# A change to a kernel

A Trainium2 kernel in Tile for eight cores. Each change is traced through the code before it is run; then its result is given, and at the end why.

## The inputs

From the reference program:

~~~python
kernel_name = 'mk_macaron_d1_jaxref_r8_2dfe1f'
_drawn_inputs = setup_float32
def setup_float32(seed: int=0):
    np.random.seed(seed)
    _w = jnp.asarray
    def _L0_attn_setup():
        import jax, jax.numpy as jnp
        import numpy as np
        HEADS = 16
        DIM_HEAD = 64
        SEG = 64
        THETA = 10000.0
        NEG_INF = -1e+30
        def _rotate_half(t):
            t2 = t.reshape(*t.shape[:-1], t.shape[-1] // 2, 2)
            return jnp.stack((-t2[..., 1], t2[..., 0]), axis=-1).reshape(t.shape)
        key = jax.random.key(0)
        ks = jax.random.split(key, 4)
        b, n, d = (2, 512, 128)
        dim_inner = HEADS * DIM_HEAD
        seq = jax.random.normal(ks[0], (b, n, d), dtype=jnp.float32)
        g_norm = jnp.ones((d,), dtype=jnp.float32)
        W_qkv = jax.random.normal(ks[1], (d, 3 * dim_inner), dtype=jnp.float32) * d ** (-0.5)
        W_out = jax.random.normal(ks[2], (dim_inner, d), dtype=jnp.float32) * dim_inner ** (-0.5)
        pm = jax.random.normal(ks[3], (2, HEADS, 16, DIM_HEAD), dtype=jnp.float32) * 0.02
        return {'seq': seq, 'g_norm': g_norm, 'W_qkv': W_qkv, 'W_out': W_out, 'pm': pm}
    _L0_attn_in = _L0_attn_setup()
    def _L0_ffn_setup():
        import jax, jax.numpy as jnp
        import numpy as np
        D_MODEL = 128
        N_EXPERTS = 8
        TOP_K = 2
        HIDDEN = 4 * D_MODEL
        key = jax.random.key(0)
        ks = jax.random.split(key, 6)
        B, S = (2, 256)
        x = jax.random.normal(ks[0], (B, S, D_MODEL), dtype=jnp.float32)
        shared_w1 = jax.random.normal(ks[1], (HIDDEN, D_MODEL), dtype=jnp.float32) * 0.02
        shared_w2 = jax.random.normal(ks[2], (D_MODEL, HIDDEN), dtype=jnp.float32) * 0.02
        experts_w1 = jax.random.normal(ks[3], (N_EXPERTS, HIDDEN, D_MODEL), dtype=jnp.float32) * 0.02
        experts_w2 = jax.random.normal(ks[4], (N_EXPERTS, D_MODEL, HIDDEN), dtype=jnp.float32) * 0.02
        gate_w = jax.random.normal(ks[5], (N_EXPERTS, D_MODEL), dtype=jnp.float32) * 0.02
        return {'x': x, 'shared_w1': shared_w1, 'shared_w2': shared_w2, 'experts_w1': experts_w1, 'experts_w2': experts_w2, 'gate_w': gate_w}
    _L0_ffn_in = _L0_ffn_setup()
    _d = {'L0_attn_seq': _L0_attn_in['seq'], 'L0_attn_g_norm': _L0_attn_in['g_norm'], 'L0_attn_W_qkv': _L0_attn_in['W_qkv'], 'L0_attn_W_out': _L0_attn_in['W_out'], 'L0_attn_pm': _L0_attn_in['pm'], 'L0_ffn_shared_w1': _L0_ffn_in['shared_w1'], 'L0_ffn_shared_w2': _L0_ffn_in['shared_w2'], 'L0_ffn_experts_w1': _L0_ffn_in['experts_w1'], 'L0_ffn_experts_w2': _L0_ffn_in['experts_w2'], 'L0_ffn_gate_w': _L0_ffn_in['gate_w']}
    _x0 = _d['L0_attn_seq']
    _d['L0_attn_seq'] = jax.random.normal(jax.random.fold_in(jax.random.key(0), 1), (8, 256, 128), dtype=_x0.dtype)
    del _x0
    return _d
def setup_float32(seed=0):
    import zlib
    import numpy as np
    out = dict(_drawn_inputs(seed))
    spreads = {'L0_attn_g_norm': (1.0, 0.2)}
    factors = {'L0_attn_pm': 31.897}
    for name, (base, spread) in spreads.items():
        noise = np.random.default_rng([zlib.crc32(name.encode()), seed]).standard_normal(out[name].shape)
        drawn = base * np.exp(spread * noise) if base else spread * noise
        out[name] = jnp.asarray(drawn.astype(out[name].dtype))
    for name, factor in factors.items():
        out[name] = (out[name] * factor).astype(out[name].dtype)
    return out
def setup_inputs():
    return {k: jnp.asarray(v).astype(jnp.bfloat16) for k, v in setup_float32(0).items()}
~~~

## The kernel

This version passes the check below. Lines that stand in the diff are not repeated here, as marked.

~~~python
import numpy as np
import ml_dtypes
import concourse.bass as bass
import concourse.tile as tile
from concourse import mybir
BF = mybir.dt.bfloat16
F32 = mybir.dt.float32
AF = mybir.ActivationFunctionType
OP = mybir.AluOpType
AX = mybir.AxisListType
NEG = -1.0e30
# ... lines 12 to 17 stand in the diff
def _consts():
    p = np.arange(128)
    c = p % 32
    t = np.arange(256)
# ... lines 22 to 51 stand in the diff
        o += a.shape[1]
    arr = np.concatenate([a for _, a in parts], axis=1).astype(ml_dtypes.bfloat16)
    return arr, off
def kernel(tc, ins, outs):
    nc = tc.nc
    with tc.tile_pool(name="w", bufs=1) as wp, tc.tile_pool(name="sb", bufs=1) as sb, \
            tc.tile_pool(name="wk", bufs=2) as wk, tc.psum_pool(name="ps", bufs=2) as pp:
# ... lines 59 to 75 stand in the diff
        a, b = off[n]
        return cst[rows, a:b]
    ident = C("ident")
    w1T, w2T = [], []
    sw1 = wp.tile([128, 1, 512], BF, name="sw1")
    nc.sync.dma_start_transpose(out=sw1[:], in_=ins["L0_ffn_shared_w1"][:, :])
    sw2 = wp.tile([128, 4, 128], BF, name="sw2")
# ... lines 83 to 88 stand in the diff
        b = wp.tile([128, 4, 256], BF, name=f"w2_{q}")
        nc.sync.dma_start_transpose(out=b[:], in_=w2d[q * 256:(q + 1) * 256, :])
# ... lines 91 to 113 stand in the diff
        mv.append(a)
# ... lines 115 to 172 stand in the diff
            nc.vector.tensor_copy(dst, tp[:])
        else:
# ... lines 175 to 192 stand in the diff
        nc.vector.tensor_tensor(s[:, 2:3], s[:, 1:2], p[:], OP.mult)
# ... lines 194 to 345 stand in the diff
~~~

## The check

Each version is built for the chip and then run in the instruction-level simulator with its race detector on. The run must end, and the outputs must be finite and agree with the reference within bounds. A version can fail by a data race, a semaphore race, a deadlock, NaN or inf, wrong values, a read of memory that it has not written, or a refusal by the build. The simulator fills memory that was never written with NaN and refuses most reads of bytes that still belong to an earlier tile. Tile gives a tile its slot at its first write; tiles of one tag take their slots in the order in which the code first writes them, while other ready work may be reordered; a deadlock over slots is found when the kernel is built. The race detector takes semaphore waits and drains, with what follows from them, as order. Queue order serves between TensorE's matmuls and transposes, except in the row-tile case below; on another engine it does not order a compute instruction's write after an earlier compute instruction's read, whatever the distance. It also counts as data races, when nothing orders them, two engines on one PSUM bank and 32-partition quadrant, reads included; two matmuls from different row tiles of one tiling mode into one bank and quadrant; and two Pool instructions in which different Q7 cores both read or both write the same 16 partitions, the cores being counted from each operand's start partition. A wait on an engine's compute instruction covers its earlier compute instructions. Most reads of SBUF or PSUM bytes last written under another tensor's name are refused, padding included.

## Change 1, to the kernel above

~~~diff
--- before.py
+++ after.py
@@ -12,6 +12,7 @@
 BIG = 3.0e38
 EPS_LN = 1e-5
 EPS_RMS = float(np.finfo(np.float32).eps)
+NWARM = 20
 ALL = [list(range(8))]
 def input_shard_spec():
     return {"L0_attn_seq": (("core_a", "core_b", "hbm"), None, None)}
@@ -22,30 +23,29 @@
     inv = 1.0 / (np.float32(10000.0) ** (np.arange(0, 64, 2, dtype=np.float32) / np.float32(64)))
     ang = t[None, :].astype(np.float32) * inv[c][:, None]
     cos, sin = np.cos(ang), np.sin(ang)
-    ident = np.eye(128)
     i64 = np.arange(64)
     mask = np.where(i64[None, :] <= (p % 64)[:, None], 0.0, NEG)
     maskT = np.zeros((128, 64))
     maskT[64:] = np.where(i64[:, None] <= i64[None, :], 0.0, NEG)
-    lsel = np.zeros((128, 16, 2))
+    idd = np.concatenate([np.eye(64)] * 2)
+    lsel = np.zeros((128, 4, 2))
     psel = np.zeros((128, 2, 2, 8))
+    dlt = np.zeros((128, 4))
     for seg in range(2):
         for h4 in range(4):
             for g in range(4):
-                r = 32 * seg + h4 * 4 + g
-                lsel[r, h4 * 4 + g, seg] = -1.0
+                r = 16 * seg + h4 * 4 + g
+                lsel[r, h4, seg] = -1.0
                 psel[r, g // 2, seg, (g % 2) * 4 + h4] = -1.0
-    idd = np.zeros((128, 64))
-    idd[64:] = np.eye(64)
-    par = np.zeros((128, 2))
-    for r in range(128):
-        par[r, (r // 16) % 2] = 1.0
-    hm = np.zeros((128, 4))
+                dlt[r, g] = 1.0
+    hm = np.zeros((128, 8))
+    sm = np.zeros((128, 2))
     for r in range(128):
         hm[r, r // 32] = 1.0
-    parts = [("ident", ident), ("mask", mask), ("maskT", maskT), ("cos", cos), ("sin", sin),
-             ("lsel", lsel.reshape(128, -1)), ("psel", psel.reshape(128, -1)), ("idd", idd),
-             ("par", par), ("hm", hm)]
+        hm[r, 4 + (r // 16) % 4] = 1.0
+        sm[r, r // 64] = 1.0
+    parts = [("ident", np.eye(128)), ("hm", hm), ("mask", mask), ("maskT", maskT), ("cos", cos), ("sin", sin),
+             ("lsel", lsel.reshape(128, -1)), ("psel", psel.reshape(128, -1)), ("idd", idd), ("dlt", dlt), ("sm", sm)]
     off, o = {}, 0
     for n, a in parts:
         off[n] = (o, o + a.shape[1])
@@ -59,17 +59,17 @@
         _body(nc, tc, ins, outs, wp, sb, wk, pp)
 def _body(nc, tc, ins, outs, wp, sb, wk, pp):
     def hps():
-        return pp.tile([128, 2, 512], F32, name="hps", tag="h", bufs=2)
+        return pp.tile([128, 2, 512], F32, name="hps", tag="h", bufs=3)
     def yps(shape=(128, 512), dt=F32):
-        return pp.tile(list(shape), dt, name="yps", tag="y", bufs=4)
+        return pp.tile(list(shape), dt, name="yps", tag="y", bufs=2)
     arr, off = _consts()
+    NA = off["hm"][1]
     cd = nc.inline_tensor(arr, name="kconst")
-    xs = []
-    xin = ins["L0_attn_seq"][0].rearrange("(c p) d -> c p d", p=128)
+    xin = ins["L0_attn_seq"][0].rearrange("(c p) d -> p c d", p=128)
     xbf = sb.tile([128, 2, 128], BF, name="xbf")
-    nc.sync.dma_start(out=xbf[:], in_=xin.rearrange("c p d -> p c d"))
+    nc.sync.dma_start(out=xbf[:], in_=xin)
     cst = wp.tile([128, arr.shape[1]], BF, name="cst")
-    nc.scalar.dma_start(out=cst[:], in_=cd[:, :])
+    nc.scalar.dma_start(out=cst[:, 0:NA], in_=cd[:, 0:NA])
     gw = wp.tile([8, 128], BF, name="gw")
     nc.scalar.dma_start(out=gw[:], in_=ins["L0_ffn_gate_w"][:, :])
     def C(n, rows=slice(0, 128)):
@@ -83,6 +83,9 @@
     nc.sync.dma_start_transpose(out=sw2[:], in_=ins["L0_ffn_shared_w2"][:, :])
     w1d = ins["L0_ffn_experts_w1"].rearrange("e h d -> (e h) d")
     w2d = ins["L0_ffn_experts_w2"].rearrange("e d h -> (e d) h")
+    gn = wp.tile([128, 1], BF, name="gn")
+    pmk = wp.tile([16, 1024], BF, name="pmk")
+    pmv = wp.tile([128, 2, 64], BF, name="pmv")
     for q in range(4):
         a = wp.tile([128, 1, 1024], BF, name=f"w1_{q}")
         nc.sync.dma_start_transpose(out=a[:], in_=w1d[q * 1024:(q + 1) * 1024, :])
@@ -91,23 +94,31 @@
         for r in range(2):
             w1T.append(lambda c, a=a, r=r: a[:, 0, r * 512 + c * 128: r * 512 + c * 128 + 128])
             w2T.append(lambda c, b=b, r=r: b[:, c, r * 128:(r + 1) * 128])
+        if q == 1:
+            nc.sync.dma_start(out=pmk[:].rearrange("p (h d) -> p h d", d=64), in_=ins["L0_attn_pm"][0].rearrange("h p d -> p h d"))
+            nc.sync.dma_start(out=cst[:, NA:], in_=cd[:, NA:])
+        if q == 2:
+            nc.sync.dma_start(out=pmv[:], in_=ins["L0_attn_pm"][1].rearrange("(k g) p d -> (g p) k d", k=2))
+            nc.sync.dma_start(out=gn[:], in_=ins["L0_attn_g_norm"].rearrange("(d o) -> d o", o=1))
     w1T.append(lambda c: sw1[:, 0, c * 128:(c + 1) * 128])
     w2T.append(lambda c: sw2[:, c, :])
     wq = wp.tile([128, 3072], BF, name="wq")
-    nc.scalar.dma_start(out=wq[:], in_=ins["L0_attn_W_qkv"][:, :])
+    nc.sync.dma_start(out=wq[:, 0:2048], in_=ins["L0_attn_W_qkv"][:, 0:2048])
+    nc.sync.dma_start(out=wq[:, 2048:3072], in_=ins["L0_attn_W_qkv"][:, 2048:3072])
     wo = wp.tile([128, 8, 128], BF, name="wo")
-    nc.scalar.dma_start(out=wo[:], in_=ins["L0_attn_W_out"].rearrange("(c p) d -> p c d", p=128))
-    gn = wp.tile([128, 1], BF, name="gn")
-    nc.gpsimd.dma_start(out=gn[:], in_=ins["L0_attn_g_norm"].rearrange("(d o) -> d o", o=1))
-    pmk = wp.tile([16, 1024], BF, name="pmk")
-    nc.gpsimd.dma_start(out=pmk[:].rearrange("p (h d) -> p h d", d=64), in_=ins["L0_attn_pm"][0].rearrange("h p d -> p h d"))
-    pmv = wp.tile([128, 2, 64], BF, name="pmv")
-    nc.gpsimd.dma_start(out=pmv[:], in_=ins["L0_attn_pm"][1].rearrange("(k g) p d -> (g p) k d", k=2))
-    mhalf = wp.tile([128, 2], F32, name="mhalf")
-    nc.gpsimd.memset(mhalf[:], -0.5)
+    nc.sync.dma_start(out=wo[:], in_=ins["L0_attn_W_out"].rearrange("(c p) d -> p c d", p=128))
+    warm = wp.tile([128, 256], BF, name="warm")
+    nc.vector.memset(warm[:], 0.0)
+    tiny = wp.tile([1, 8], F32, name="tiny")
+    nc.scalar.activation(tiny[:, 0:1], warm[0:1, 0:1], AF.Silu)
+    wps = yps()
+    for _ in range(NWARM):
+        nc.tensor.matmul(wps[:, 0:256], warm[:, 0:128], warm[:, :], start=True, stop=True)
     etile = wp.tile([128, 1], F32, name="etile")
     nc.gpsimd.memset(etile[:], float(np.e))
-    mv, lx = [], []
+    mhalf = wp.tile([128, 1], F32, name="mhalf")
+    nc.gpsimd.memset(mhalf[:], -0.5)
+    mv, lx, m2 = [], [], []
     for T in range(2):
         a = wp.tile([128, 8], F32, name=f"mv{T}")
         nc.gpsimd.memset(a[:], -BIG)
@@ -115,58 +126,23 @@
         b = wp.tile([128, 16], F32, name=f"lx{T}")
         nc.gpsimd.memset(b[:], -BIG)
         lx.append(b)
-    lsel = wp.tile([128, 16, 2, 64], BF, name="lsel")
-    nc.gpsimd.tensor_copy(lsel[0:64], C("lsel", slice(0, 64)).rearrange("p (a b) -> p a b", b=2).unsqueeze(3).to_broadcast([64, 16, 2, 64]))
-    nc.gpsimd.tensor_copy(lsel[64:128], C("idd", slice(64, 128)).unsqueeze(1).unsqueeze(1).to_broadcast([64, 16, 2, 64]))
-    psel = wp.tile([64, 2, 2, 8, 16], BF, name="psel")
-    nc.gpsimd.tensor_copy(psel[:].rearrange("p a b c d -> p (a b c) d"), C("psel", slice(0, 64)).unsqueeze(2).to_broadcast([64, 32, 16]))
-    hmf = wp.tile([128, 6], F32, name="hmf")
-    nc.gpsimd.tensor_copy(hmf[:, 0:4], C("hm"))
-    nc.gpsimd.tensor_copy(hmf[:, 4:6], C("par"))
-    pmvb = wp.tile([128, 2, 2, 65], BF, name="pmvb")
-    for x in range(2):
-        nc.gpsimd.tensor_scalar(pmvb[:, :, x, 0:64], pmv[:], scalar1=hmf[:, 4 + x:5 + x], scalar2=None, op0=OP.mult)
-        for k in range(2):
-            nc.gpsimd.tensor_copy(pmvb[:, k, x, 64:65], hmf[:, 4 + x:5 + x])
-    vaug, rt = [], []
-    for T in range(2):
-        v = wp.tile([128, 16, 65], BF, name=f"vaug{T}")
-        nc.gpsimd.memset(v[:, :, 64:65], 1.0)
-        vaug.append(v)
-        r = wp.tile([128, 64], BF, name=f"rt{T}")
-        nc.gpsimd.tensor_copy(r[64:128], C("maskT", slice(64, 128)))
-        rt.append(r)
     gps = yps()
     nc.tensor.matmul(gps[:, 0:8], gw[:, :], C("ident", slice(0, 8))[:, 0:8], start=True, stop=True)
     gwT = wp.tile([128, 8], BF, name="gwT")
     nc.vector.tensor_copy(gwT[:], gps[:, 0:8])
-    pps = yps()
-    for g in range(4):
-        for e in range(2):
-            nc.tensor.matmul(pps[:, (g * 2 + e) * 16:(g * 2 + e) * 16 + 16], pmk[:, g * 256 + e: (g + 1) * 256: 2],
-                             C("ident", slice(0, 16))[:, 0:16], start=True, stop=True)
-    pk = wp.tile([128, 4, 2, 16], BF, name="pk")
-    nc.vector.tensor_copy(pk[:].rearrange("p a b c -> p (a b c)"), pps[:, 0:128])
-    pkb = wp.tile([128, 4, 2, 4, 16], BF, name="pkb")
-    for h in range(4):
-        nc.gpsimd.tensor_scalar(pkb[:, :, :, h, :].rearrange("p a b c -> p (a b) c"), pk[:].rearrange("p a b c -> p (a b) c"),
-                                scalar1=hmf[:, h:h + 1], scalar2=None, op0=OP.mult)
-    def layernorm(xt, which):
+    def ln_stats(xt, eps):
         st = wk.tile([128, 6], F32, name="bnst", tag="bnst")
         nc.vector.bn_stats(st[:], xt)
         mvv = wk.tile([128, 2], F32, name="bnag", tag="bnag")
         nc.vector.bn_aggr(mvv[:], st[:])
-        vv = wk.tile([128, 1], F32, name="vv", tag="vv")
-        if which == "ffn":
-            nc.vector.tensor_scalar(vv[:], mvv[:, 1:2], scalar1=EPS_LN, scalar2=None, op0=OP.add)
-        else:
-            nc.vector.tensor_scalar(vv[:], mvv[:, 1:2], scalar1=1.0 + EPS_RMS, scalar2=EPS_RMS * EPS_LN, op0=OP.mult, op1=OP.add)
         rs = wk.tile([128, 1], F32, name="rs", tag="rs")
-        nc.gpsimd.tensor_tensor(rs[:], vv[:], mhalf[:, 0:1], OP.pow)
+        nc.vector.tensor_scalar(mvv[:, 1:2], mvv[:, 1:2], scalar1=eps, scalar2=None, op0=OP.add)
+        nc.gpsimd.tensor_tensor(rs[:], mvv[:, 1:2], mhalf[:], OP.pow)
+        return mvv, rs
+    def ln_to(dst, xt, eps, scale=None):
+        mvv, rs = ln_stats(xt, eps)
         xn = wk.tile([128, 128], BF, name="xn", tag="xn")
         nc.vector.tensor_scalar(xn[:], xt, scalar1=mvv[:, 0:1], scalar2=rs[:], op0=OP.subtract, op1=OP.mult)
-        return xn
-    def transpose_to(dst, xn, scale=None):
         tp = yps((128, 128), BF)
         nc.tensor.transpose(tp[:], xn[:], ident)
         if scale is None:
@@ -175,18 +151,20 @@
             nc.vector.tensor_scalar(dst, tp[:], scalar1=scale, scalar2=None, op0=OP.mult)
     def gating(xnT, T):
         lp = yps()
-        nc.tensor.matmul(lp[:, 0:8], xnT[:, T * 128:(T + 1) * 128], gwT[:], start=True, stop=True)
+        nc.tensor.matmul(lp[:, 0:8], xnT, gwT[:], start=True, stop=True)
         L = lx[T]
         nc.vector.tensor_copy(L[:, 0:8], lp[:, 0:8])
         m8 = wk.tile([128, 8], F32, name="m8", tag="m8")
         nc.vector.max(m8[:], L[:, 0:8])
-        nc.vector.tensor_copy(mv[T][:, 0:2], m8[:, 0:2])
-        L2 = wk.tile([128, 16], F32, name="L2", tag="L2")
-        nc.vector.match_replace(out=L2[:], in_to_replace=mv[T][:], in_values=L[:], imm_value=BIG)
         d = wk.tile([128, 1], F32, name="gd", tag="gd")
         nc.vector.tensor_tensor(d[:], m8[:, 1:2], m8[:, 0:1], OP.subtract)
         p = wk.tile([128, 1], F32, name="gp", tag="gp")
         nc.gpsimd.tensor_tensor(p[:], etile[:], d[:], OP.pow)
+        nc.vector.tensor_copy(mv[T][:, 0:2], m8[:, 0:2])
+        L2 = wk.tile([128, 16], F32, name="L2", tag="L2")
+        nc.vector.match_replace(out=L2[:], in_to_replace=mv[T][:], in_values=L[:], imm_value=BIG)
+        mk = wk.tile([128, 8], F32, name="mk", tag="mk")
+        nc.vector.tensor_scalar(mk[:], L2[:, 0:8], scalar1=1.0e38, scalar2=None, op0=OP.is_ge)
         s = wk.tile([128, 4], F32, name="gs", tag="gs")
         nc.vector.tensor_scalar(s[:, 0:1], p[:], scalar1=2.0, scalar2=2.0, op0=OP.mult, op1=OP.add)
         nc.vector.reciprocal(s[:, 1:2], s[:, 0:1])
@@ -194,152 +172,239 @@
         nc.vector.tensor_tensor(s[:, 3:4], s[:, 1:2], s[:, 2:3], OP.subtract)
         eq = wk.tile([128, 8], F32, name="eq", tag="eq")
         nc.vector.tensor_scalar(eq[:], L[:, 0:8], scalar1=m8[:, 0:1], scalar2=s[:, 3:4], op0=OP.is_equal, op1=OP.mult)
-        mk = wk.tile([128, 8], F32, name="mk", tag="mk")
-        nc.vector.tensor_scalar(mk[:], L2[:, 0:8], scalar1=1.0e38, scalar2=None, op0=OP.is_ge)
         gt = wk.tile([128, 8], F32, name=f"gt{T}", tag=f"gt{T}")
         nc.vector.scalar_tensor_tensor(gt[:], eq[:], s[:, 2:3], mk[:], op0=OP.add, op1=OP.mult)
         return gt
-    def ffn(xt, outt):
-        xnT = wk.tile([128, 256], BF, name="xnT", tag="xnT")
+    GROUPS = [(8,), (0, 1), (2, 3), (4, 5), (6, 7)]
+    def ffn_h(xnT, es):
+        hp = hps()
+        hv = hp[:].rearrange("p a (b t) -> p (a b) t", t=128)
+        for k, e in enumerate(es):
+            for c in range(4):
+                nc.tensor.matmul(hv[:, k * 4 + c, :], w1T[e](c), xnT, start=True, stop=True)
+        n = 4 * len(es)
+        hs = wk.tile([128, 8, 128], BF, name="hs", tag="hs", bufs=4)
+        nc.scalar.activation(hs[:, 0:n], hv[:, 0:n], AF.Silu)
+        return hs
+    def ffn_y(hs, es, gt, src, acc, last=None):
+        yp = yps()
+        for k, e in enumerate(es):
+            for c in range(4):
+                nc.tensor.matmul(yp[:, k * 128:(k + 1) * 128], hs[:, k * 4 + c, :], w2T[e](c), start=(k == 0 and c == 0),
+                                 stop=True, skip_group_check=True)
+        for k, e in enumerate(es):
+            a = src if e == 8 else acc
+            o = last if (last is not None and e == es[-1]) else acc
+            nc.vector.scalar_tensor_tensor(o, yp[:, k * 128:(k + 1) * 128], 0.5 if e == 8 else gt[:, e:e + 1], a, op0=OP.mult, op1=OP.add)
+    x1 = [sb.tile([128, 128], F32, name=f"x1_{T}") for T in range(2)]
+    xnT = [sb.tile([128, 128], BF, name=f"xnT_{T}") for T in range(2)]
+    for T in range(2):
+        ln_to(xnT[T][:], xbf[:, T, :], EPS_LN)
+    gts = [gating(xnT[T][:], T) for T in range(2)]
+    hlast = None
+    prev = []
+    for es in GROUPS:
+        cur = []
         for T in range(2):
-            xn = layernorm(xt[T], "ffn")
-            transpose_to(xnT[:, T * 128:(T + 1) * 128], xn)
-        gts = [gating(xnT, T) for T in range(2)]
-        for k, e in enumerate([8] + list(range(8))):
+            hs = ffn_h(xnT[T][:], es)
+            cur.append((hs, es, gts[T], xbf[:, T, :], x1[T][:]))
+            hlast = hs
+        for a in prev:
+            ffn_y(*a)
+        prev = cur
+    for a in prev:
+        ffn_y(*a)
+    nc.scalar.activation(tiny[:, 1:2], hlast[0:1, 7, 0:1], AF.Exp)
+    hmf = wp.tile([128, 8], F32, name="hmf")
+    nc.gpsimd.tensor_copy(hmf[:], C("hm"))
+    gnf = wp.tile([128, 1], F32, name="gnf")
+    nc.gpsimd.tensor_scalar(gnf[:], gn[:], scalar1=float((1.0 + EPS_RMS) ** -0.5), scalar2=None, op0=OP.mult)
+    pps = yps()
+    for g in range(4):
+        for e in range(2):
+            nc.tensor.matmul(pps[:, (g * 2 + e) * 16:(g * 2 + e) * 16 + 16], pmk[:, g * 256 + e: (g + 1) * 256: 2],
+                             C("ident", slice(0, 16))[:, 0:16], start=True, stop=True)
+    pk = wp.tile([128, 4, 2, 16], BF, name="pk")
+    nc.vector.tensor_copy(pk[:].rearrange("p a b c -> p (a b c)"), pps[:, 0:128])
+    QK = [wp.tile([128, 4, 4, 2, 80], BF, name=f"QK{T}") for T in range(2)]
+    for T in range(2):
+        for s in range(2):
+            nc.gpsimd.tensor_copy(QK[T][:, :, 2:4, s, 64:80], pk[:])
+    lsel = wp.tile([128, 4, 2, 64], BF, name="lsel")
+    nc.gpsimd.memset(lsel[0:64], 0.0)
+    nc.gpsimd.tensor_copy(lsel[0:32], C("lsel", slice(0, 32)).rearrange("p (a b) -> p a b", b=2).unsqueeze(3).to_broadcast([32, 4, 2, 64]))
+    nc.gpsimd.tensor_copy(lsel[64:128], C("idd", slice(64, 128)).unsqueeze(1).unsqueeze(1).to_broadcast([64, 4, 2, 64]))
+    psel = wp.tile([128, 4, 8, 16], BF, name="psel")
+    nc.gpsimd.tensor_copy(psel[:], C("psel").rearrange("p (a b) -> p a b", b=8).unsqueeze(3).to_broadcast([128, 4, 8, 16]))
+    pkb = wp.tile([128, 4, 2, 8, 16], BF, name="pkb")
+    nc.gpsimd.memset(pkb[:], 0.0)
+    for g in range(4):
+        for h in range(4):
+            nc.gpsimd.tensor_scalar(pkb[:, g, :, (g % 2) * 4 + h, :], pk[:, g], scalar1=hmf[:, h:h + 1], scalar2=None, op0=OP.mult)
+    pmvb = wp.tile([128, 2, 4, 65], BF, name="pmvb")
+    for x in range(4):
+        nc.gpsimd.tensor_scalar(pmvb[:, :, x, 0:64], pmv[:], scalar1=hmf[:, 4 + x:5 + x], scalar2=None, op0=OP.mult)
+    for k in range(2):
+        nc.gpsimd.tensor_copy(pmvb[:, k, :, 64], hmf[:, 4:8])
+    vaug, RT, rtp = [], [], []
+    for T in range(2):
+        v = wp.tile([128, 16, 65], BF, name=f"vaug{T}")
+        nc.gpsimd.memset(v[:, :, 64:65], 1.0)
+        vaug.append(v)
+        r = wp.tile([128, 4, 64], BF, name=f"RT{T}")
+        nc.gpsimd.memset(r[0:64], 0.0)
+        nc.gpsimd.tensor_copy(r[64:128], C("maskT", slice(64, 128)).unsqueeze(1).to_broadcast([64, 4, 64]))
+        RT.append(r)
+        r = wp.tile([128, 64], BF, name=f"rtp{T}")
+        nc.gpsimd.memset(r[:], 0.0)
+        rtp.append(r)
+        c = wp.tile([128, 128], BF, name=f"m2_{T}")
+        nc.gpsimd.memset(c[:], 0.0)
+        m2.append(c)
+    xaT = [sb.tile([128, 128], BF, name=f"xaT{T}") for T in range(2)]
+    Sps, at, AVp, avp = {}, {}, {}, {}
+    x2 = [sb.tile([128, 128], F32, name=f"x2_{T}") for T in range(2)]
+    def a_proj(T):
+        ln_to(xaT[T][:], x1[T][:], EPS_RMS * EPS_LN / (1.0 + EPS_RMS), scale=gnf[:, 0:1])
+        cosb = C("cos")[:, T * 128:(T + 1) * 128].unsqueeze(1).to_broadcast([128, 8, 128])
+        sinb = C("sin")[:, T * 128:(T + 1) * 128].unsqueeze(1).to_broadcast([128, 8, 128])
+        for u in range(2):
             hp = hps()
-            hv = hp[:].rearrange("p a (b t) -> p (a b) t", t=256)
-            for c in range(4):
-                nc.tensor.matmul(hv[:, c, :], w1T[e](c), xnT[:], start=True, stop=True)
-            hs = wk.tile([128, 4, 256], BF, name="hs", tag="hs", bufs=3)
-            nc.scalar.activation(hs[:], hv, AF.Silu)
-            for T in range(2):
-                yp = yps()
-                for c in range(4):
-                    nc.tensor.matmul(yp[:, 0:128], hs[:, c, T * 128:(T + 1) * 128], w2T[e](c), start=(c == 0), stop=(c == 3))
-                src = xt[T] if k == 0 else outt[T][:]
-                sc = 0.5 if e == 8 else gts[T][:, e:e + 1]
-                nc.vector.scalar_tensor_tensor(outt[T][:], yp[:, 0:128], sc, src, op0=OP.mult, op1=OP.add)
-    x1 = [sb.tile([128, 128], F32, name=f"x1_{T}") for T in range(2)]
-    ffn([xbf[:, T, :] for T in range(2)], x1)
-    xaT = sb.tile([128, 256], BF, name="xaT")
-    for T in range(2):
-        xn = layernorm(x1[T][:], "attn")
-        transpose_to(xaT[:, T * 128:(T + 1) * 128], xn, scale=gn[:, 0:1])
-    cosb = C("cos").unsqueeze(1).to_broadcast([128, 4, 256])
-    sinb = C("sin").unsqueeze(1).to_broadcast([128, 4, 256])
-    QK = []
-    for g in range(4):
-        hp = hps()
-        hv = hp[:].rearrange("p a (b t) -> p (a b) t", t=256)
-        for j, (base, e) in enumerate(((0, 0), (0, 1), (1024, 0), (1024, 1))):
-            nc.tensor.matmul(hv[:, j, :], wq[:, base + g * 256 + e: base + (g + 1) * 256: 2], xaT[:], start=True, stop=True)
-        qs = wk.tile([128, 4, 256], BF, name="qs", tag="qs")
-        nc.scalar.copy(qs[:], hv)
-        m1 = wk.tile([128, 4, 256], BF, name="m1", tag="m1")
-        m2 = wk.tile([128, 4, 256], BF, name="m2", tag="m2")
-        nc.vector.tensor_tensor(m1[:], qs[:], cosb, OP.mult)
-        nc.vector.tensor_tensor(m2[:], qs[:], sinb, OP.mult)
-        qk = sb.tile([128, 4, 256], BF, name=f"qk{g}")
-        nc.vector.tensor_tensor(qk[:, 0::2, :], m1[:, 0::2, :], m2[:, 1::2, :], OP.subtract)
-        nc.vector.tensor_tensor(qk[:, 1::2, :], m1[:, 1::2, :], m2[:, 0::2, :], OP.add)
-        QK.append(qk)
-    for T in range(2):
+            hv = hp[:].rearrange("p a (b t) -> p (a b) t", t=128)
+            for k in range(2):
+                g = 2 * u + k
+                for j, (base, e) in enumerate(((0, 0), (0, 1), (1024, 0), (1024, 1))):
+                    nc.tensor.matmul(hv[:, k * 4 + j, :], wq[:, base + g * 256 + e: base + (g + 1) * 256: 2], xaT[T][:], start=True, stop=True)
+            qs = wk.tile([128, 8, 128], BF, name="qs", tag="qs")
+            nc.scalar.copy(qs[:], hv)
+            a = wk.tile([128, 8, 128], BF, name="ra", tag="ra")
+            b = wk.tile([128, 8, 128], BF, name="rb", tag="rb")
+            nc.vector.tensor_tensor(a[:], qs[:], cosb, OP.mult)
+            nc.vector.tensor_tensor(b[:], qs[:], sinb, OP.mult)
+            dst = QK[T][:, 2 * u:2 * u + 2].rearrange("p g j s k -> p (g j) s k")[:, :, :, 0:64]
+            av = a[:].rearrange("p j (s k) -> p j s k", k=64)
+            bv = b[:].rearrange("p j (s k) -> p j s k", k=64)
+            nc.vector.tensor_tensor(dst[:, 0::2], av[:, 0::2], bv[:, 1::2], OP.subtract)
+            nc.vector.tensor_tensor(dst[:, 1::2], av[:, 1::2], bv[:, 0::2], OP.add)
+    def a_v(T):
         hp = hps()
         for n in range(2):
-            nc.tensor.matmul(hp[:, n, :], xaT[:, T * 128:(T + 1) * 128], wq[:, 2048 + n * 512: 2048 + (n + 1) * 512], start=True, stop=True)
+            nc.tensor.matmul(hp[:, n, :], xaT[T][:], wq[:, 2048 + n * 512: 2048 + (n + 1) * 512], start=True, stop=True)
         nc.scalar.copy(vaug[T][:, :, 0:64], hp[:].rearrange("p a (b d) -> p (a b) d", d=64))
-    x2 = [sb.tile([128, 128], F32, name=f"x2_{T}") for T in range(2)]
-    for T in range(2):
-        ts = slice(T * 128, (T + 1) * 128)
-        sg = [slice(T * 128 + s * 64, T * 128 + s * 64 + 64) for s in range(2)]
-        m = wk.tile([128, 32], BF, name="m", tag="m")
-        nc.gpsimd.memset(m[:], 0.0)
+    def hd(pair, h4):
+        return pair[h4 // 2][:, h4 % 2]
+    def a_s(T):
+        pr = [hps(), hps()]
         for h4 in range(4):
-            r = slice(32 * h4, 32 * h4 + 32)
-            S = yps()
-            Sv = S[:, 0:320].rearrange("p (g k) -> p g k", k=80)
-            nc.tensor.matmul(Sv[:, :, 0:64], ident, C("mask").unsqueeze(1).to_broadcast([128, 4, 64]), start=True, stop=True)
+            Sv = hd(pr, h4)[:, 0:320].rearrange("p (g k) -> p g k", k=80)
+            nc.tensor.matmul(Sv[:, :, 0:64], ident, C("mask").unsqueeze(1).to_broadcast([128, 4, 64]), start=True, stop=True, skip_group_check=True)
+        for g in range(4):
+            for e in range(2):
+                for h4 in range(4):
+                    r = slice(32 * h4, 32 * h4 + 32)
+                    Sv = hd(pr, h4)[:, 0:320].rearrange("p (g k) -> p g k", k=80)
+                    for s in range(2):
+                        nc.tensor.matmul(Sv[s * 64:s * 64 + 64, g, :], QK[T][r, g, e, s, 0:64], QK[T][r, g, 2 + e, s, :],
+                                         start=False, stop=True, skip_group_check=True, tile_position=(32 * h4, 64 * s))
+        m = wk.tile([128, 16], BF, name="m", tag="m")
+        for i in range(2):
+            nc.vector.tensor_reduce(m[:, 8 * i:8 * i + 8], pr[i][:, :, 0:320].rearrange("p a (g k) -> p a g k", k=80), AX.X, OP.max)
+        nc.vector.tensor_tensor(m2[T][:, 0:32].rearrange("p (s k) -> p s k", k=16), m[:].unsqueeze(1).to_broadcast([128, 2, 16]),
+                                C("sm").unsqueeze(2).to_broadcast([128, 2, 16]), OP.mult)
+    def a_st(T):
+        mt = yps()
+        nc.tensor.matmul(mt[:, 0:64], m2[T][:], C("idd"), start=True, stop=True)
+        nc.vector.tensor_tensor(RT[T][0:32], mt[0:32, 0:64].unsqueeze(1).to_broadcast([32, 4, 64]),
+                                C("dlt", slice(0, 32)).unsqueeze(2).to_broadcast([32, 4, 64]), OP.mult)
+        nc.scalar.copy(rtp[T][0:32], mt[0:32, 0:64])
+        pr = [hps(), hps()]
+        avt = yps()
+        av = avt[:, 0:256].rearrange("p (k t) -> p k t", t=128)
+        for h4 in range(4):
+            nc.tensor.matmul(hd(pr, h4)[:, 0:256], lsel[:, h4].rearrange("p a b -> p (a b)"), RT[T][:], start=True, stop=True,
+                             skip_group_check=True)
+        for kg in range(2):
+            for s in range(2):
+                nc.tensor.matmul(av[:, kg, s * 64:s * 64 + 64], psel[:, kg * 2 + s].rearrange("p a b -> p (a b)"), rtp[T][:],
+                                 start=(kg == 0 and s == 0), stop=True, skip_group_check=True)
+        for kg in range(2):
+            for e in range(2):
+                for g in (2 * kg, 2 * kg + 1):
+                    nc.tensor.matmul(av[:, kg, :], pkb[:, g, e].rearrange("p a b -> p (a b)"), QK[T][:, g, e, :, 0:64],
+                                     start=False, stop=True, skip_group_check=True)
+        for hp in range(2):
             for g in range(4):
                 for e in range(2):
-                    for s in range(2):
-                        nc.tensor.matmul(Sv[s * 64:s * 64 + 64, g, 0:64], QK[g][r, e, sg[s]], QK[g][r, 2 + e, sg[s]],
-                                         start=False, stop=True, skip_group_check=True, tile_position=(32 * h4, 64 * s))
-                for e in range(2):
-                    nc.tensor.matmul(Sv[:, g, 64:80], QK[g][r, e, ts], pk[r, g, e, :], start=False, stop=True,
-                                     skip_group_check=True, tile_position=(32 * h4, 0))
-            nc.vector.tensor_reduce(m[:, h4 * 4:h4 * 4 + 4], Sv, AX.X, OP.max)
-        mt = yps()
-        for s in range(2):
-            nc.tensor.matmul(mt[32 * s:32 * s + 32, 0:64], m[64 * s:64 * s + 64, :], C("ident", slice(64 * s, 64 * s + 64))[:, 64 * s:64 * s + 64],
-                             start=True, stop=True, tile_position=(64 * s, 32 * s))
-        nc.vector.tensor_copy(rt[T][0:64, :], mt[0:64, 0:64])
-        at = wk.tile([128, 4, 4, 64], BF, name="at", tag="at")
-        for h4 in range(4):
-            r = slice(32 * h4, 32 * h4 + 32)
-            S = yps()
-            Sv = S[:, 0:256].rearrange("p (g k) -> p g k", k=64)
-            for g in range(4):
-                nc.tensor.matmul(Sv[:, g, :], lsel[:, h4 * 4 + g].rearrange("p a b -> p (a b)"), rt[T][:], start=(g == 0), stop=True,
-                                 skip_group_check=True)
-            for g in range(4):
-                for e in range(2):
-                    for s in range(2):
-                        nc.tensor.matmul(Sv[s * 64:s * 64 + 64, g, :], QK[g][r, 2 + e, sg[s]], QK[g][r, e, sg[s]],
-                                         start=False, stop=True, skip_group_check=True, tile_position=(32 * h4, 64 * s))
-            nc.scalar.activation(at[:, h4], Sv, AF.Exp, scale=0.125)
-        ap_ps = yps()
-        av = ap_ps[:, 0:256].rearrange("p (k t) -> p k t", t=128)
-        for kg in range(2):
-            for s in range(2):
-                nc.tensor.matmul(av[:, kg, s * 64:s * 64 + 64], psel[:, kg, s].rearrange("p a b -> p (a b)"), rt[T][0:64, :], start=(kg == 0 and s == 0), stop=True,
-                                 skip_group_check=True)
-            for e in range(2):
-                for g2 in range(2):
-                    g = kg * 2 + g2
-                    nc.tensor.matmul(av[g2 * 64:g2 * 64 + 64, kg, :], pkb[:, g, e].rearrange("p a b -> p (a b)"), QK[g][:, e, ts],
-                                     start=False, stop=True, skip_group_check=True, tile_position=(0, 64 * g2))
+                    for h4 in (2 * hp, 2 * hp + 1):
+                        r = slice(32 * h4, 32 * h4 + 32)
+                        for s in range(2):
+                            nc.tensor.matmul(hd(pr, h4)[s * 64:s * 64 + 64, g * 64:(g + 1) * 64], QK[T][r, g, 2 + e, s, 0:64], QK[T][r, g, e, s, 0:64],
+                                             start=False, stop=True, skip_group_check=True, tile_position=(32 * h4, 64 * s))
+        ex = wk.tile([128, 4, 256], BF, name="at", tag="at")
         apm = wk.tile([128, 2, 128], BF, name="apm", tag="apm")
         nc.scalar.activation(apm[:], av, AF.Exp, scale=0.125)
-        O = wk.tile([128, 4, 4, 64], BF, name="O", tag="O")
-        for rg in range(4):
-            g2, hh = rg // 2, rg % 2
-            AV = yps()
-            Av = AV[:, 0:260].rearrange("p (k x d) -> p k x d", k=2, x=2)
-            for kg in range(2):
-                nc.tensor.matmul(AV[:, kg * 130:(kg + 1) * 130], apm[32 * rg:32 * rg + 32, kg, :],
-                                 pmvb[32 * rg:32 * rg + 32, kg].rearrange("p a b -> p (a b)"), start=(kg == 0), stop=True,
-                                 skip_group_check=True, tile_position=(32 * rg, 0))
-            for kg in range(2):
-                for x in range(2):
-                    g, h4 = kg * 2 + g2, hh * 2 + x
+        for i in range(2):
+            nc.scalar.activation(ex[:, 2 * i:2 * i + 2], pr[i][:, :, 0:256], AF.Exp, scale=0.125)
+        at[T] = (ex, apm)
+    def a_av(T):
+        ex, apm = at[T]
+        pr = [hps(), hps()]
+        Av = [pr[g // 2][:, g % 2, 0:260] for g in range(4)]
+        for g in range(4):
+            for s in range(2):
+                nc.tensor.matmul(Av[g][s * 64:s * 64 + 64, :], apm[64 * (g % 2):64 * (g % 2) + 64, g // 2, s * 64:s * 64 + 64],
+                                 pmvb[64 * (g % 2):64 * (g % 2) + 64, g // 2].rearrange("p a b -> p (a b)"), start=True, stop=True,
+                                 skip_group_check=True, tile_position=(64 * (g % 2), 64 * s))
+        O = wk.tile([128, 16, 64], BF, name="O", tag="O")
+        for gp in range(2):
+            for g in (2 * gp, 2 * gp + 1):
+                for h4 in range(4):
                     for s in range(2):
-                        nc.tensor.matmul(Av[s * 64:s * 64 + 64, kg, x, :], at[s * 64:s * 64 + 64, h4, g, :],
+                        nc.tensor.matmul(Av[g][s * 64:s * 64 + 64, h4 * 65:(h4 + 1) * 65], ex[s * 64:s * 64 + 64, h4, g * 64:(g + 1) * 64],
                                          vaug[T][s * 64:s * 64 + 64, 4 * g + h4, :], start=False, stop=True,
                                          skip_group_check=True, tile_position=(64 * s, 64 * s))
-            rc = wk.tile([128, 2, 2], F32, name="rc", tag="rc")
-            nc.vector.reciprocal(rc[:], Av[:, :, :, 64])
-            for kg in range(2):
-                g = kg * 2 + g2
-                nc.vector.tensor_tensor(O[:, g, hh * 2:hh * 2 + 2, :], Av[:, kg, :, 0:64],
-                                        rc[:, kg, :].unsqueeze(2).to_broadcast([128, 2, 64]), OP.mult)
+            v4 = pr[gp][:, :, 0:260].rearrange("p a (h d) -> p a h d", d=65)
+            rc = wk.tile([128, 2, 4], F32, name="rc", tag="rc")
+            nc.vector.reciprocal(rc[:], v4[:, :, :, 64])
+            nc.vector.tensor_tensor(O[:, gp * 8:gp * 8 + 8, :].rearrange("p (a h) d -> p a h d", h=4), v4[:, :, :, 0:64],
+                                    rc[:].unsqueeze(3).to_broadcast([128, 2, 4, 64]), OP.mult)
         tp = yps((128, 8, 128), BF)
-        Of = O[:].rearrange("p g h d -> p (g h d)")
-        for c in range(8):
-            nc.tensor.transpose(tp[:, c, :], Of[:, c * 128:(c + 1) * 128], ident)
+        Of = O[:].rearrange("p g d -> p (g d)")
         ot = wk.tile([128, 8, 128], BF, name="ot", tag="ot")
-        nc.scalar.copy(ot[:], tp[:])
+        for hf in range(2):
+            for c in range(4 * hf, 4 * hf + 4):
+                nc.tensor.transpose(tp[:, c, :], Of[:, c * 128:(c + 1) * 128], ident)
+            nc.scalar.copy(ot[:, 4 * hf:4 * hf + 4], tp[:, 4 * hf:4 * hf + 4])
         wps = yps()
         for c in range(8):
             nc.tensor.matmul(wps[:, 0:128], ot[:, c, :], wo[:, c, :], start=(c == 0), stop=(c == 7))
         nc.vector.tensor_tensor(x2[T][:], wps[:, 0:128], x1[T][:], OP.add)
-    x3 = [sb.tile([128, 128], F32, name=f"x3_{T}") for T in range(2)]
-    ffn([x2[T][:] for T in range(2)], x3)
+    for T in range(2):
+        a_proj(T)
+        a_v(T)
+    for T in range(2):
+        a_s(T)
+    for T in range(2):
+        a_st(T)
+    nc.scalar.activation(tiny[:, 2:3], at[1][0][0:1, 3, 0:1], AF.Silu)
+    for T in range(2):
+        a_av(T)
     every = sb.tile([128, 2, 8, 128], BF, name="every")
     o = outs[0].rearrange("b (c p) d -> p c b d", p=128)
-    for T in range(2):
-        y = sb.tile([128, 128], BF, name=f"yo{T}")
-        nc.vector.tensor_copy(y[:], x3[T][:])
+    x3 = [sb.tile([128, 128], F32, name=f"x3_{T}") for T in range(2)]
+    xfT = [sb.tile([128, 128], BF, name=f"xfT_{T}") for T in range(2)]
+    for T in range(2):
+        ln_to(xfT[T][:], x2[T][:], EPS_LN)
+        gt = gating(xfT[T][:], T)
+        yo = sb.tile([128, 128], BF, name=f"yo{T}")
+        prev = None
+        for es in GROUPS:
+            hs = ffn_h(xfT[T][:], es)
+            if prev:
+                ffn_y(*prev)
+            prev = (hs, es, gt, x2[T][:], x3[T][:])
+        ffn_y(*prev, last=yo[:])
         with tc.collective(replica_groups=ALL, shared_outs=[every[:, T]], sems=1, stream=T) as cc:
-            inc = cc.remote_dma_broadcast_einops(every[:, T], y[:], remote_sem=cc.sems[0], repeat="R p f -> S p R f")
+            inc = cc.remote_dma_broadcast_einops(every[:, T], yo[:], remote_sem=cc.sems[0], repeat="R p f -> S p R f")
             cc.wait_inc(cc.sems[0], inc, acquire=[every[:, T]])
         nc.sync.dma_start(out=o[:, T], in_=every[:, T])
~~~

### Trace

1. The hunks, in the diff's order.
   - Constants: `ident` and `hm` come first; `lsel` becomes [128,4,2], `idd` two stacked identities, `dlt` and `sm` are new, `par` goes.
   - Pools: tag `h` goes from 2 to 3 slots of two banks, tag `y` from 4 to 2 slots of one bank.
   - Loads: `cst` arrives in two DMAs split at `NA`; `wq` in two; `gn`, `pmk`, `pmv` move to the sync queue.
   - Warm-up: 20 matmuls into one `yps()` tile, and ACT table touches through `tiny`.
   - Gating and layernorm are reordered; epsilon is folded into `gnf`.
   - FFN: per T, experts in pairs, `hs` with 4 slots, `ffn_y` delayed by one group.
   - Attention: stages `a_proj`, `a_v`, `a_s`, `a_st`, `a_av`; `QK` is one tile per T with the pm keys appended; S, S^T and AV go into pairs of `hps()` tiles.
   - Tail: FFN per T, with the last write in bf16 to `yo`.

2. PSUM space: 3 × 2 + 2 × 1 = 8 banks, and there are 8. `tp` is [128,8,128] bf16 = 2048 bytes, one bank. It fits exactly.

3. Can the slots deadlock? In FFN, group 0 takes `hs` slots 1 and 2, group 1 takes 3 and 4, then `ffn_y` of group 0 frees two before group 2 writes. The last group's extra reader is `tiny[:, 1:2]`, an ACT instruction with its input ready. In `a_s` T=0 takes two `h` slots; T=1 takes the third, then one that T=0's `tensor_reduce` frees. In `a_st` the `y` order is mt0, avt0, mt1, avt1; mt1 needs only the readers of mt0, which wait on nothing later. Tag `at` has two slots for two tiles. No cycle appears.

4. FFN accumulation. `start=(k == 0 and c == 0)` clears the bits of the whole bank on all four quadrants. Expert k=1's first matmul into columns 128:256 finds clear bits and overwrites, then adds. This is the one-`first_mm` idiom that the Trainium skill's PSUM page gives for groups in disjoint columns. For es=(8,), n=4, so `hv[:, 0:4]` is what was written. `hlast[0:1, 7, 0:1]` belongs to group (6,7), where n=8, hence written.

5. Are new tiles fully written before being read? `lsel`: memset 0:64, selector 0:32, idd 64:128. `RT`: memset 0:64, maskT 64:128, then 0:32 overwritten. `rtp`, `pkb` and `m2` are memset whole. `pmvb` gets 0:64 for four x, and column 64 for each k. `QK[...,64:80]` is filled only for j=2,3, and only `2 + e` is read over 80 columns; other reads take 0:64. `vaug` column 64 is memset and 0:64 copied. The second `cst` DMA covers every column past `NA`, and `C("hm")` ends exactly at `NA`.

6. Do the selector values agree? `m` column 8i+4a+g equals 4·h4+g. `m2` places it at 16·s+4·h4+g through `sm`, and `mt` row r = 16·seg+4·h4+g matches `lsel`, `psel` and `dlt`. `RT` spreads row r over g by `dlt`, so bank h4 receives minus the max at column block g. `gnf` carries (1+eps)^-0.5 while the added epsilon is divided by 1+eps; the product equals the old formula. Values hold.

7. Row tiles in `a_s`: `tile_position=(32 * h4, 64 * s)` writes `hd(pr, h4)`. For h4=0,1 these are the two banks of pr[0]; for h4=2,3 those of pr[1]. Each 32-row tile has its own bank, and the mask matmul uses the full array, another mode. Columns 64:80 find bits cleared by the mask matmul's start. `a_st` uses the same map, and its `av` matmuls are all K=128, M=128. Clean.

8. Row tiles in `a_av`. The first writes are `apm[64 * (g % 2):64 * (g % 2) + 64, g // 2, s * 64:s * 64 + 64]` with `tile_position=(64 * (g % 2), 64 * s)`: K=64, M=64, into `Av[g][s * 64:s * 64 + 64, :]`. Later `ex[s * 64:s * 64 + 64, h4, g * 64:(g + 1) * 64]` with `tile_position=(64 * s, 64 * s)`: again K=64, M=64, same bank, same quadrants. By hand:
   - g=0, s=0: (0,0), then (0,0). Same row tile.
   - g=0, s=1: (0,64), then (64,64). Row tiles 0 and 64, bank of g=0, partitions 64–127.
   - g=1, s=0: (64,0), then (0,0). Row tiles 64 and 0, partitions 0–63.
   - g=3, s=0: the same as g=1, in pr[1]'s second bank.
   Both families are in the 64×64 mode. The removed code had the pm matmul at `tile_position=(32 * rg, 0)` with K=32, M=128, a different mode from its 64×64 followers, so that clash is new.

9. Does anything order the g=0, s=1 pair? Between them stand the apm matmuls of g=1,2,3 and ex g=0, h4=0, s=0, all on TensorE and all 64×64. The ex matmuls wait on the ACT Exp for `ex` and on the copy into `vaug`; both depend on PE work before `a_av`, so neither wait implies that this apm matmul has finished. `nc.vector.reciprocal` waits on PE, but no PE instruction in the loop waits back on it: gp=1 writes pr[1], a tile that DVE has not read. The first return wait is at the transposes of `O`, after all the ex matmuls. Tile leaves these two TensorE instructions to queue order, which does not serve across row tiles of one tiling mode in one bank and quadrant. The Trainium skill's PSUM page says that different row tiles may not access one bank at once and that software must synchronise them. Nothing here does.

10. Remaining places. In `tp`, ACT reads half 0 while PE would write half 1 of one bank; Tile serialises two engines on a bank. `mt` is read by DVE and ACT, which is covered likewise. `RT`'s product has one PSUM input and one SBUF input. Pool touches no PSUM: `pk`, `hmf` and `cst` are all SBUF. The collective is unchanged except for the source `yo`, whose last write has e=7 with accumulator `x3`.

11. Weighing: values, slots and written bytes close. The unordered pair in `a_av` does not depend on the schedule, since no wait stands between the two families. The forecast is a data race at the AV banks, between pm-value matmuls and attention matmuls of the other 64-row tile.

Verdict before the run: it fails with a data race (chance of passing: 9 in 100).

### Result

The version failed with a data race.

~~~text
concourse.bass_interp.WorkerRaceCondition: Worker process crashed during simulation: 1 (exit code 1), 2 (exit code 1), 3 (exit code 1), 4 (exit code 1), 5 (exit code 1), 6 (exit code 1), 7 (exit code 1), 8 (exit code 1)
Worker 1 raised bass_rust.PsumBankConflict: PSUM bank conflict (core 0): PE WRITE(hps_969) and the earlier PE WRITE(hps_969) both use PSUM bank 4, partitions 64-95, and nothing orders them: the earlier instruction is PE instruction #1030 and engine PE is only synchronized with PE instructions through #962. PSUM collision: two Tensor Engine matmuls from different row tiles (stationary operands at SBUF partitions 0 and 64, tiling mode 64x64) write the same PSUM bank quadrant (partitions 64-127 and 64-127) without ordering. The PE array runs different row tiles of one tiling mode concurrently; on [cut]
Prior Instruction I-972 :  PE Matmult out=[dt.float32@hps_969_set+65536:[[1024, 64], [1, 260]]] in=[dt.bfloat16@pmvb_507_set:[[520, 64], [1, 260]], dt.bfloat16@apm_872_set+64:[[256, 64], [1, 64]]] start_tensor_calc=True stop_tensor_calc=True tile_size=(64, 64) tile_position=(0, 64) ldweights=False  layer=timed_kernel
Current Instruction I-981 :  PE Matmult out=[dt.float32@hps_969_set+65536:[[1024, 64], [1, 65]]] in=[dt.bfloat16@vaug0_514_set+66560:[[1040, 64], [1, 65]], dt.bfloat16@at_871_set+65536:[[1024, 64], [1, 64]]] start_tensor_calc=False stop_tensor_calc=True tile_size=(64, 64) tile_position=(64, 64) ldweights=False  layer=timed_kernel
Prior Instruction Traceback:
File "kernel.py", line 59, in kernel
_body(nc, tc, ins, outs, wp, sb, wk, pp)
File "kernel.py", line 391, in _body
a_av(T)
File "kernel.py", line 355, in a_av
nc.tensor.matmul(Av[g][s * 64:s * 64 + 64, :], apm[64 * (g % 2):64 * (g % 2) + 64, g // 2, s * 64:s * 64 + 64],
E
~~~

## Trying a fix

Steps 8 and 9 found this fault. I-972 is the `apm` matmul of g=1's neighbour case g=0, s=1 at (0, 64); I-981 is the `ex` matmul at (64, 64). Both are 64x64 in `hps_969`, bank 4, and PE is synchronised only through #962; the message is cut.

~~~diff
--- before.py
+++ after.py
@@ -352,8 +352,7 @@
         Av = [pr[g // 2][:, g % 2, 0:260] for g in range(4)]
         for g in range(4):
-            for s in range(2):
-                nc.tensor.matmul(Av[g][s * 64:s * 64 + 64, :], apm[64 * (g % 2):64 * (g % 2) + 64, g // 2, s * 64:s * 64 + 64],
-                                 pmvb[64 * (g % 2):64 * (g % 2) + 64, g // 2].rearrange("p a b -> p (a b)"), start=True, stop=True,
-                                 skip_group_check=True, tile_position=(64 * (g % 2), 64 * s))
+            nc.tensor.matmul(Av[g], apm[64 * (g % 2):64 * (g % 2) + 64, g // 2, :],
+                             pmvb[64 * (g % 2):64 * (g % 2) + 64, g // 2].rearrange("p a b -> p (a b)"), start=True, stop=True,
+                             skip_group_check=True, tile_position=(64 * (g % 2), 0))
         O = wk.tile([128, 16, 64], BF, name="O", tag="O")
         for gp in range(2):
~~~

One K=64, M=128 matmul per g replaces two. Its mode is 64x128, while the `ex` matmuls stay 64x64, as the removed code mixed 32x128 with 64x64 in one bank. Its start clears all four quadrants, and rows and values stay the same. The `ex` matmuls of s=0 and s=1 write different quadrants. No space is added. The risks are a refusal of the 64x128 mode or a later fault that this one hid; both look small. Chance of passing: 88 in 100.

The patched version passed the check.

The pass confirms that one matmul per g, 64x128 beside the 64x64 `ex` matmuls, leaves no reported race and keeps the values; the patched version was not run on a chip. It cures the fault by the check's rule, which names row tiles of one tiling mode, and adds no wait. It gives up only the split of the pm-value matmul by s. No other printed place needs mending.

## Why change 1 failed

Queue order does not serve between TensorE instructions from different row tiles of one tiling mode in one bank and quadrant. Before the change the pm-value matmul had K=32, M=128, another mode than its 64x64 followers. The Trainium skill's PSUM page says software must synchronise row tiles on one bank, and gives measured error 1004 for such pairs at four or more fp32 columns per matmul; the reported pair writes 260 and 65 columns.

The trace in hindsight. Steps 8 and 9 decided it, and both hold: step 8 listed the very pair that the run reported, and step 9 found no wait that orders it. Step 11's "no wait stands between the two families" holds only in that sense, since by step 9 the `ex` matmuls do wait, on ACT work that does not depend on this apm matmul.

From the apm matmul of g=0, s=1 there are six apm matmuls for g=1,2,3 and one ex matmul (h4=0, s=0) before the follower, so seven intervene in the code. Eight ids, 973 to 980, lie between the pair; what the one left over belongs to is not printed.

Step 8 also pointed to the repair. It contrasted the removed K=32, M=128 matmul with its 64×64 followers, and the patched version restores such a difference of mode with K=64, M=128, for each g.

The first run settled this pair and, since a slot deadlock is found when the kernel is built, the slots of step 3. It did not reach the comparison of values. The patched version ran to the end and passed, so the values of step 6 and the rest of the new staging, the tail included, passed with it. No second fault showed.

To carry over. When a change moves small matmuls to new tile positions, list for each PSUM bank and quadrant the row tile of every writer, and check that writers of one tiling mode share a row tile or have between them a wait that implies the earlier one has finished, or an explicit drain.
